# A change to a kernel

A Trainium2 kernel in Tile for eight cores. Each change is traced through the code before it is run; then its result is given, and at the end why.

## The inputs

From the reference program:

~~~python
kernel_name = 'mk_flamingo_gated_d1_seqx_r4_4b00b1'
~~~

The reference program's inputs, by name, type and shape, before any split over the cores:

~~~text
x: bfloat16 [8, 256, 512]
fside_S2_0: bfloat16 [256]
ctx_2048: bfloat16 [8, 256, 512]
g_xattn: bfloat16 [1]
g_ffn: bfloat16 [1]
L0_xattn_k: bfloat16 [32, 512]
L0_ffn_router_w: bfloat16 [512, 8]
L0_ffn_gate_w: bfloat16 [8, 512, 1024]
L0_ffn_up_w: bfloat16 [8, 512, 1024]
L0_ffn_down_w: bfloat16 [8, 1024, 512]
~~~

## The kernel

This version passes the check below.

~~~python
import concourse.bass as bass
import concourse.tile as tile
from concourse import mybir
from concourse.kernels.custom_comms.mesh import tile_mesh_einops_device
F32 = mybir.dt.float32
BF16 = mybir.dt.bfloat16
F16 = mybir.dt.float16
U32 = mybir.dt.uint32
I32 = mybir.dt.int32
ALU = mybir.AluOpType
ACTF = mybir.ActivationFunctionType
AX = mybir.AxisListType
ET = mybir.EngineType
SHARD = ("core_a", "core_b", "hbm")
GROUPS = [list(range(8))]
C = 64
EPS = 1e-5
def input_shard_spec():
    return {
        "x": (None, SHARD, None),
        "ctx_2048": (None, SHARD, None),
        "fside_S2_0": (SHARD,),
        "L0_xattn_k": (SHARD, None),
        "L0_ffn_gate_w": (SHARD, None, None),
        "L0_ffn_up_w": (SHARD, None, None),
        "L0_ffn_down_w": (SHARD, None, None),
    }
def bc(ap, axis, n):
    u = ap.unsqueeze(axis)
    shape = list(u.shape)
    shape[axis] = n
    return u.to_broadcast(shape)
def kernel(tc: tile.TileContext, ins: dict, outs: list) -> None:
    nc = tc.nc
    x, ctx = ins["x"], ins["ctx_2048"]
    kin, skip = ins["L0_xattn_k"], ins["fside_S2_0"]
    rw = ins["L0_ffn_router_w"]
    gw, uw, dw = ins["L0_ffn_gate_w"], ins["L0_ffn_up_w"], ins["L0_ffn_down_w"]
    out = outs[0]
    kpad = nc.dram_tensor("kpad", [1, 256], BF16, kind="Internal")
    with (
        tc.sbuf_pool(name="const", bufs=1) as cp,
        tc.sbuf_pool(name="big", bufs=1) as bp,
        tc.sbuf_pool(name="work", bufs=2) as wp,
    ):
        nc.scalar.preload_act_table(ACTF.Silu)
        zero = cp.tile([1, 128], BF16, name="zero")
        nc.vector.memset(zero[:], 0.0)
        hank = bp.tile([128, 4, 512], BF16, name="hank")
        xt = [bp.tile([128, 512], BF16, name=f"x{t}") for t in range(2)]
        ct = [bp.tile([128, 512], BF16, name=f"c{t}") for t in range(2)]
        gws = bp.tile([128, 4, 1024], BF16, name="gws")
        uws = bp.tile([128, 4, 1024], BF16, name="uws")
        dws = bp.tile([128, 8, 512], BF16, name="dws")
        skt = cp.tile([128, 2], BF16, name="skt")
        gg = cp.tile([128, 2], BF16, name="gg")
        rwb = cp.tile([128, 4, 8], BF16, name="rwb")
        def rows(src, t):
            return src[:, :, :].rearrange("b (t d) l -> t d b l", t=2)[1 - t]
        with tc.manual_schedule(engines={ET.SP}):
            nc.sync.dma_start(out=xt[0][:], in_=rows(x, 0))
            nc.sync.dma_start(
                out=hank[:, 2:4], in_=bass.AP(kin, 2 * 512 - 127, [[1, 128], [512, 2], [1, 512]])
            )
            nc.sync.dma_start(out=ct[0][:], in_=rows(ctx, 0))
            nc.sync.dma_start(out=xt[1][:], in_=rows(x, 1))
            nc.sync.dma_start(out=ct[1][:], in_=rows(ctx, 1))
            nc.sync.dma_start(out=kpad[:, 128:256], in_=kin[0:1, 0:128])
            nc.sync.dma_start(out=kpad[:, 0:128], in_=zero[:])
            nc.sync.dma_start(
                out=hank[:, 1], in_=bass.AP(kin, 512 - 127, [[1, 128], [1, 512]])
            )
            nc.sync.dma_start(
                out=hank[:, 0, 128:512], in_=bass.AP(kin, 1, [[1, 128], [1, 384]])
            )
            nc.sync.dma_start(
                out=rwb[:], in_=rw[:, :].rearrange("(k p) e -> p k e", p=128)
            )
            for t in range(2):
                nc.sync.dma_start(
                    out=skt[:, t : t + 1],
                    in_=bass.AP(skip, 16 * (1 - t), [[1, 16], [0, 8], [1, 1]]),
                )
            nc.sync.dma_start(
                out=gg[:, 0:1], in_=ins["g_xattn"][:].partition_broadcast(128)
            )
            nc.sync.dma_start(
                out=gg[:, 1:2], in_=ins["g_ffn"][:].partition_broadcast(128)
            )
            nc.sync.dma_start(
                out=hank[:, 0, 0:128], in_=bass.AP(kpad, 1, [[1, 128], [1, 128]])
            )
            nc.sync.dma_start(out=gws[:], in_=gw[0].rearrange("(k p) i -> p k i", p=128))
            nc.sync.dma_start(out=uws[:], in_=uw[0].rearrange("(k p) i -> p k i", p=128))
            nc.sync.dma_start(out=dws[:], in_=dw[0].rearrange("(k p) i -> p k i", p=128))
        ones = cp.tile([128, 128], BF16, name="ones")
        onesf = cp.tile([128, 128], F32, name="onesf")
        identb = cp.tile([128, 128], BF16, name="identb")
        identf = cp.tile([128, 128], F32, name="identf")
        identh = cp.tile([128, 128], F16, name="identh")
        flipb = cp.tile([128, 128], BF16, name="flipb")
        mhalf = cp.tile([128, 1], F32, name="mhalf")
        iq = cp.tile([128, 128], F32, name="iq")
        prow = cp.tile([128, 1], F32, name="prow")
        pint = cp.tile([128, 1], I32, name="pint")
        ustrict = cp.tile([128, 128], BF16, name="ustrict")
        slot = cp.tile([128, 512], F16, name="slot")
        iota8 = cp.tile([128, 8], F32, name="iota8")
        def sel(out_, in_, step, base, mult, op):
            nc.gpsimd.affine_select(
                out=out_[:], in_=in_[:], pattern=[[step, 128]], compare_op=op,
                fill=0.0, base=base, channel_multiplier=mult,
            )
        def iota(ap, pattern, mult):
            nc.gpsimd.iota(ap, pattern, base=0, channel_multiplier=mult,
                           allow_small_or_imprecise_dtypes=True)
        x2 = [bp.tile([128, 512], F32, name=f"x2_{t}") for t in range(2)]
        hh = [bp.tile([128, 512], F16, name=f"h_{t}") for t in range(2)]
        mask = [bp.tile([128, 8], BF16, name=f"mask{t}") for t in range(2)]
        xs = [bp.tile([128, 512], F32, name=f"xs{t}") for t in range(2)]
        Pm = [bp.tile([128, 512], F16, name=f"P{t}") for t in range(2)]
        toep = bp.tile([128, 4, 512], BF16, name="toep")
        kva = [bp.tile([128, 4, 2, 512], F16, name=f"kva{t}") for t in range(2)]
        kvb = [bp.tile([128, 4, 2, 512], F16, name=f"kvb{t}") for t in range(2)]
        cT = [bp.tile([128, 4, 128], BF16, name=f"cT{t}") for t in range(2)]
        va = [bp.tile([128, 4, 128], F16, name=f"va{t}") for t in range(2)]
        vb = [bp.tile([128, 4, 128], F16, name=f"vb{t}") for t in range(2)]
        v = [bp.tile([128, 512], F32, name=f"v{t}") for t in range(2)]
        st_a = [bp.tile([128, 6], F32, name=f"st_a{t}") for t in range(2)]
        st_b = [bp.tile([128, 4, 6], F32, name=f"st_b{t}") for t in range(2)]
        tg = cp.tile([128, 2], F32, name="tg")
        rwf = cp.tile([128, 4, 8], F32, name="rwf")
        blk = [cp.tile([128, 128], F32, name=f"blk{t}") for t in range(2)]
        x2T = [bp.tile([128, 4, 128], F32, name=f"x2T{t}") for t in range(2)]
        def norm_coeffs(mv, key):
            ve = bp.tile([128, 1], F32, name=f"ve{key}")
            rs = bp.tile([128, 1], F32, name=f"rs{key}")
            nb = bp.tile([128, 1], F32, name=f"nb{key}")
            nc.gpsimd.tensor_scalar(ve[:], mv[:, 1:2], EPS, None, ALU.add)
            nc.gpsimd.tensor_tensor(rs[:], ve[:], mhalf[:], ALU.pow)
            nc.gpsimd.tensor_tensor(nb[:], mv[:, 0:1], rs[:], ALU.mult)
            nc.gpsimd.tensor_scalar(nb[:], nb[:], -1.0, None, ALU.mult)
            return rs, nb
        with (
            tc.psum_pool(name="mm", bufs=4) as mm,
            tc.psum_pool(name="pt", bufs=2) as pt,
            tc.psum_pool(name="pa", bufs=1) as pa,
            tc.psum_pool(name="pr", bufs=1) as pr,
            tc.manual_schedule(engines={ET.PE, ET.DVE, ET.Activation, ET.Pool}),
        ):
            prods = {}
            def c_transpose(t):
                cps = pt.tile([128, 512], BF16, name="tp")
                for lt in range(4):
                    nc.tensor.transpose(
                        cps[:, lt * 128 : (lt + 1) * 128],
                        ct[t][:, lt * 128 : (lt + 1) * 128], identb[:],
                    )
                nc.scalar.copy(out=cT[t][:].rearrange("p a b -> p (a b)"), in_=cps[:])
            def norm(t):
                mv = bp.tile([128, 2], F32, name=f"mv{t}")
                nc.vector.bn_stats(st_a[t][:], xt[t][:])
                nc.vector.bn_aggr(mv[:], st_a[t][:])
                rs, nb = norm_coeffs(mv, f"a{t}")
                nc.scalar.activation(
                    v[t][:], xt[t][:], ACTF.Identity, bias=nb[:, 0:1], scale=rs[:, 0:1]
                )
            def split(t):
                vps = pt.tile([128, 512], F32, name="tp")
                for lt in range(4):
                    nc.tensor.transpose(
                        vps[:, lt * 128 : (lt + 1) * 128],
                        v[t][:, lt * 128 : (lt + 1) * 128], identf[:],
                    )
                va32 = wp.tile([128, 512], F32, name="va32")
                nc.vector.tensor_scalar(
                    va32[:].bitcast(U32), vps[:].bitcast(U32), 0xFFE00000, None,
                    ALU.bitwise_and,
                )
                nc.scalar.copy(out=va[t][:].rearrange("p a b -> p (a b)"), in_=va32[:])
                nc.vector.tensor_tensor(
                    vb[t][:].rearrange("p a b -> p (a b)"), vps[:], va32[:], ALU.subtract
                )
            def products(t, mt):
                for h2 in range(2):
                    cs = slice(h2 * 64, h2 * 64 + 64)
                    for dst, src in ((kva[t], va[t]), (kvb[t], vb[t])):
                        nc.vector.tensor_tensor(
                            dst[:, mt, h2].rearrange("p (i j b) -> p i j b", i=8, j=8),
                            bc(src[:, mt, cs].rearrange("p (i b) -> p i b", i=8), 2, 8),
                            bc(cT[t][:, mt, cs].rearrange("p (j b) -> p j b", j=8), 1, 8),
                            ALU.mult,
                        )
            def skip_term(t):
                w = wp.tile([128, 512], F32, name="w")
                nc.gpsimd.tensor_tensor(w[:], v[t][:], ct[t][:], ALU.mult)
                sps = pt.tile([128, 512], F32, name="tp")
                nc.tensor.matmul(sps[:], blk[t][:], w[:], start=True, stop=True)
                ss = wp.tile([128, 512], F32, name="ss")
                nc.scalar.copy(out=ss[:], in_=sps[:])
                nc.gpsimd.tensor_tensor(ss[:], ss[:], ct[t][:], ALU.mult)
                nc.gpsimd.tensor_add(out=xs[t][:], in0=ss[:], in1=xt[t][:])
            def flip(h):
                fp = pt.tile([128, 512], F32, name="tp")
                nc.tensor.matmul(fp[:], flipb[:], hank[:, h], start=True, stop=True)
                nc.scalar.copy(out=toep[:, h], in_=fp[:])
            def causal(ap, n):
                nc.gpsimd.affine_select(
                    out=ap, in_=ap, pattern=[[0, n], [1, 128]], compare_op=ALU.is_ge,
                    fill=0.0, base=-127, channel_multiplier=1,
                )
            def gates():
                nc.scalar.activation(tg[:], gg[:], ACTF.Tanh)
                h2p = cp.tile([128, 1], F32, name="h2p")
                nc.vector.tensor_scalar(h2p[:], prow[:], 64.0, 1000.0, ALU.is_ge, ALU.mult)
                nc.vector.tensor_scalar(pint[:], pint[:], 7, None, ALU.bitwise_and)
                pb = cp.tile([128, 1], F32, name="pb")
                nc.vector.tensor_tensor(pb[:], pint[:], h2p[:], ALU.add)
                for t in range(2):
                    sk = cp.tile([128, 1], F32, name=f"sk{t}")
                    nc.vector.tensor_tensor(sk[:], skt[:, t : t + 1], tg[:, 0:1], ALU.mult)
                    nc.vector.tensor_scalar(
                        blk[t][:], iq[:], pb[:, 0:1], sk[:, 0:1], ALU.is_equal, ALU.mult
                    )
                nc.vector.tensor_copy(out=rwf[:], in_=rwb[:])
                rps = pr.tile([128, 512], F32, name="r")
                for k in range(4):
                    nc.tensor.matmul(
                        rps[:, 0:8], onesf[:], rwf[:, k], start=(k == 0), stop=(k == 3)
                    )
                rmean = cp.tile([128, 8], F32, name="rmean")
                nc.vector.tensor_scalar(rmean[:], rps[:, 0:8], 1.0 / 512, None, ALU.mult)
                nc.vector.tensor_tensor(rwf[:], rwf[:], bc(rmean[:], 1, 4), ALU.subtract)
            def conv(t, lt):
                yps = []
                for h2 in range(2):
                    yp = mm.tile([128, 512], F32, name="mm")
                    n = 0
                    for mt in range(lt + 1):
                        d = lt - mt
                        for kv in (kva[t], kvb[t]):
                            nc.tensor.matmul(
                                yp[:], toep[:, 2 - 2 * t + h2, d * 128 : (d + 1) * 128],
                                kv[:, mt, h2], start=(n == 0), stop=(n == 2 * lt + 1),
                            )
                            n += 1
                    yps.append(yp)
                prods[t, lt] = yps
            def prod(t, lt):
                pr_ = wp.tile([128, 8, 2, 64], F32, name="prod")
                for h2 in range(2):
                    cs = slice(h2 * 64, h2 * 64 + 64)
                    nc.vector.tensor_tensor(
                        pr_[:, :, h2, :].rearrange("p i (j b) -> p i j b", j=8),
                        prods[t, lt][h2][:].rearrange("p (i j b) -> p i j b", i=8, j=8),
                        bc(cT[t][:, lt, cs].rearrange("p (i b) -> p i b", i=8), 2, 8),
                        ALU.mult,
                    )
                src, ni = pr_, 8
                if (t, lt) != (1, 3):
                    src, ni = wp.tile([128, 4, 2, 64], F32, name="half"), 4
                    nc.gpsimd.tensor_add(out=src[:], in0=pr_[:, 0:4], in1=pr_[:, 4:8])
                prods[t, lt] = (src, ni)
            def accum(t, lt):
                ls = slice(lt * 128, (lt + 1) * 128)
                src, ni = prods[t, lt]
                A = pa.tile([128, 128], F32, name="A")
                for i in range(ni):
                    nc.tensor.matmul(
                        A[:], src[:, i].rearrange("p a b -> p (a b)"), identf[:],
                        start=(i == 0), stop=(i == ni - 1), is_transpose=True,
                    )
                nc.vector.scalar_tensor_tensor(
                    x2[t][:, ls], A[:], tg[:, 0:1], xs[t][:, ls], ALU.mult, ALU.add
                )
            def stats(t, lt):
                ls = slice(lt * 128, (lt + 1) * 128)
                nc.vector.bn_stats(st_b[t][:, lt], x2[t][:, ls])
                tps = pt.tile([128, 128], F32, name="tp")
                nc.tensor.transpose(tps[:], x2[t][:, ls], identf[:])
                nc.scalar.copy(out=x2T[t][:, lt], in_=tps[:])
            def route(t):
                mv = bp.tile([128, 2], F32, name=f"mvy{t}")
                nc.vector.bn_aggr(mv[:], st_b[t][:].rearrange("p a b -> p (a b)"))
                rs, nb = norm_coeffs(mv, f"b{t}")
                lps = pr.tile([128, 512], F32, name="r")
                for lt in range(4):
                    nc.tensor.matmul(
                        lps[:, 0:8], x2T[t][:, lt], rwf[:, lt],
                        start=(lt == 0), stop=(lt == 3),
                    )
                mx = wp.tile([128, 8], F32, name="mx")
                ix = wp.tile([128, 8], U32, name="ix")
                nc.vector.max(out=mx[:], in_=lps[:, 0:8])
                nc.vector.max_index(out=ix[:], in_max=mx[:], in_values=lps[:, 0:8])
                nc.scalar.activation(
                    hh[t][:], x2[t][:], ACTF.Identity, bias=nb[:, 0:1], scale=rs[:, 0:1]
                )
                nc.vector.tensor_scalar(
                    mask[t][:], iota8[:], ix[:, 0:1], None, ALU.is_equal
                )
                pp = pr.tile([128, 512], F32, name="r")
                if t == 0:
                    nc.tensor.matmul(pp[:, 0:8], ustrict[:], mask[0][:], start=True, stop=True)
                else:
                    nc.tensor.matmul(pp[:, 0:8], ones[:], mask[0][:], start=True, stop=False)
                    nc.tensor.matmul(pp[:, 0:8], ustrict[:], mask[1][:], start=False, stop=True)
                pm = wp.tile([128, 8], F32, name="pm")
                pos = wp.tile([128, 1], F32, name="pos")
                nc.vector.tensor_tensor(pm[:], pp[:, 0:8], mask[t][:], ALU.mult)
                nc.vector.reduce_sum(out=pos[:], in_=pm[:], axis=AX.X)
                val = wp.tile([128, 1], F32, name="val")
                nc.vector.scalar_tensor_tensor(
                    val[:], ix[:, 0:1], float(C), pos[:], ALU.mult, ALU.add
                )
                nov = wp.tile([128, 1], F32, name="nov")
                nc.vector.tensor_scalar(nov[:], pos[:], C - 0.5, None, ALU.is_lt)
                nc.vector.tensor_scalar(
                    Pm[t][:], slot[:], val[:, 0:1], nov[:, 0:1], ALU.is_equal, ALU.mult
                )
            nc.vector.memset(ones[:], 1.0)
            nc.vector.memset(onesf[:], 1.0)
            nc.vector.memset(mhalf[:], -0.5)
            sel(flipb, ones, 1, -127, 1, ALU.is_equal)
            sel(identb, ones, -1, 0, 1, ALU.is_equal)
            sel(identf, onesf, -1, 0, 1, ALU.is_equal)
            norm(0)
            causal(hank[:, 2:4, 0:128], 2)
            c_transpose(0)
            flip(2)
            flip(3)
            split(0)
            products(0, 0)
            iota(iq[:], [[1000, 2], [0, 8], [1, 8]], 0)
            iota(prow[:], [[0, 1]], 1)
            nc.gpsimd.iota(pint[:], [[0, 1]], base=0, channel_multiplier=1)
            conv(0, 0)
            products(0, 1)
            norm(1)
            causal(hank[:, 1:2, 0:128], 1)
            conv(0, 1)
            c_transpose(1)
            prod(0, 0)
            gates()
            skip_term(0)
            products(0, 2)
            conv(0, 2)
            accum(0, 0)
            flip(1)
            flip(0)
            prod(0, 1)
            products(0, 3)
            sel(ustrict, ones, 1, 0, -1, ALU.is_gt)
            iota(iota8[:], [[1, 8]], 0)
            iota(slot[:], [[1, 512]], 0)
            nc.gpsimd.tensor_copy(out=identh[:], in_=identf[:])
            split(1)
            conv(0, 3)
            accum(0, 1)
            stats(0, 0)
            prod(0, 2)
            products(1, 0)
            conv(1, 0)
            accum(0, 2)
            stats(0, 1)
            prod(0, 3)
            products(1, 1)
            skip_term(1)
            conv(1, 1)
            accum(0, 3)
            stats(0, 2)
            prod(1, 0)
            products(1, 2)
            stats(0, 3)
            conv(1, 2)
            route(0)
            accum(1, 0)
            prod(1, 1)
            products(1, 3)
            conv(1, 3)
            accum(1, 1)
            stats(1, 0)
            prod(1, 2)
            accum(1, 2)
            stats(1, 1)
            prod(1, 3)
            accum(1, 3)
            stats(1, 2)
            stats(1, 3)
            route(1)
        hs = bp.tile([128, 8, 4, C], F16, name="hs")
        X = bp.tile([128, 8, 4, C], F16, name="X")
        with tc.psum_pool(name="pd", bufs=1) as pd:
            for kc in range(4):
                hp = pd.tile([128, 512], F32, name=f"hp{kc}")
                for t in range(2):
                    nc.tensor.matmul(
                        hp[:], hh[t][:, kc * 128 : (kc + 1) * 128], Pm[t][:],
                        start=(t == 0), stop=(t == 1),
                    )
                eng = nc.scalar.copy if kc % 2 else nc.vector.tensor_copy
                eng(out=hs[:, :, kc, :], in_=hp[:].rearrange("p (e c) -> p e c", e=8))
            PT = []
            for k in range(4):
                ptp = pd.tile([128, 256], F16, name=f"ptp{k}")
                for t in range(2):
                    nc.tensor.transpose(
                        ptp[:, t * 128 : (t + 1) * 128],
                        Pm[t][:, k::4],
                        identh[:],
                    )
                a = bp.tile([128, 256], BF16, name=f"PT{k}")
                nc.any.tensor_copy(out=a[:], in_=ptp[:])
                PT.append(a)
        flat = "p s k c -> p s (k c)"
        tile_mesh_einops_device(
            tc, X[:].rearrange(flat), hs[:].rearrange(flat),
            rearrange="R P S F -> S P R F", replica_groups=GROUPS,
        )
        ys = bp.tile([128, 4, 512], BF16, name="ys")
        with (
            tc.psum_pool(name="pg", bufs=2) as pg,
            tc.psum_pool(name="pyo", bufs=1) as pyo,
        ):
            Y = [pyo.tile([128, 512], F32, name=f"Y{k}") for k in range(4)]
            for ic in range(8):
                g = pg.tile([128, 512], F32, name="g")
                u = pg.tile([128, 512], F32, name="u")
                for dst, wt in ((g, gws), (u, uws)):
                    for kc in range(4):
                        nc.tensor.matmul(
                            dst[:], wt[:, kc, ic * 128 : (ic + 1) * 128], X[:, :, kc, :],
                            start=(kc == 0), stop=(kc == 3),
                        )
                sg = wp.tile([128, 512], F32, name="sg")
                nc.scalar.activation(sg[:], g[:], ACTF.Silu)
                act = wp.tile([128, 8, C], BF16, name="act")
                nc.vector.tensor_tensor(
                    act[:].rearrange("p a b -> p (a b)"), sg[:], u[:], ALU.mult
                )
                for k in range(4):
                    nc.tensor.matmul(
                        Y[k][:], act[:].rearrange("p a b -> p (a b)")[:, k::4], dws[:, ic, :],
                        start=(ic == 0), stop=(ic == 7),
                    )
            for k in range(4):
                eng = nc.scalar.copy if k % 2 else nc.vector.tensor_copy
                eng(out=ys[:, k, :], in_=Y[k][:])
        yr = bp.tile([128, 4, 512], BF16, name="yr")
        tile_mesh_einops_device(
            tc, yr[:].rearrange("p a b -> p (a b)"), ys[:].rearrange("p a b -> p (a b)"),
            rearrange="R (S p) f -> S (R p) f", replica_groups=GROUPS,
        )
        fin = bp.tile([128, 1024], BF16, name="fin")
        with tc.psum_pool(name="pu", bufs=2) as pu:
            for t in range(2):
                up = pu.tile([128, 512], F32, name="up")
                for k in range(4):
                    nc.tensor.matmul(
                        up[:], PT[k][:, t * 128 : (t + 1) * 128], yr[:, k, :],
                        start=(k == 0), stop=(k == 3),
                    )
                nc.vector.scalar_tensor_tensor(
                    fin[:, t * 512 : (t + 1) * 512], up[:], tg[:, 1:2], x2[t][:],
                    ALU.mult, ALU.add,
                )
        every = bp.tile([128, 8, 1024], BF16, name="every")
        tile_mesh_einops_device(
            tc, every[:], fin[:], repeat="R p f -> S p R f", replica_groups=GROUPS,
        )
        for r in range(8):
            for t in range(2):
                eng = nc.sync if t else nc.scalar
                eng.dma_start(
                    out=out[:, r * 32 + 16 - t * 16 : r * 32 + 32 - t * 16, :].rearrange(
                        "b d l -> d b l"
                    ),
                    in_=every[:, r, t * 512 : (t + 1) * 512],
                )
~~~

## The check

Each version is built for the chip and then run in the instruction-level simulator with its race detector on. The run must end, and the outputs must be finite and agree with the reference within bounds. A version can fail by a data race, a semaphore race, a deadlock, NaN or inf, wrong values, a read of memory that it has not written, or a refusal by the build. The simulator fills memory that was never written with NaN and refuses most reads of bytes that still belong to an earlier tile. Tile gives a tile its slot at its first write; tiles of one tag take their slots in the order in which the code first writes them, while other ready work may be reordered; a deadlock over slots is found when the kernel is built.

## Change 1, to the kernel above

~~~diff
--- before.py
+++ after.py
@@ -13,7 +13,12 @@
 ET = mybir.EngineType
 SHARD = ("core_a", "core_b", "hbm")
 GROUPS = [list(range(8))]
-C = 64
+K = 3
+C = 16 * K
+NS = 8 * C
+CAP = 192
+HC = CAP // 2
+W = 514
 EPS = 1e-5
 def input_shard_spec():
     return {
@@ -104,7 +109,7 @@
         prow = cp.tile([128, 1], F32, name="prow")
         pint = cp.tile([128, 1], I32, name="pint")
         ustrict = cp.tile([128, 128], BF16, name="ustrict")
-        slot = cp.tile([128, 512], F16, name="slot")
+        slot = cp.tile([128, NS], F16, name="slot")
         iota8 = cp.tile([128, 8], F32, name="iota8")
         def sel(out_, in_, step, base, mult, op):
             nc.gpsimd.affine_select(
@@ -118,7 +123,7 @@
         hh = [bp.tile([128, 512], F16, name=f"h_{t}") for t in range(2)]
         mask = [bp.tile([128, 8], BF16, name=f"mask{t}") for t in range(2)]
         xs = [bp.tile([128, 512], F32, name=f"xs{t}") for t in range(2)]
-        Pm = [bp.tile([128, 512], F16, name=f"P{t}") for t in range(2)]
+        Pm = [bp.tile([128, NS], F16, name=f"P{t}") for t in range(2)]
         toep = bp.tile([128, 4, 512], BF16, name="toep")
         kva = [bp.tile([128, 4, 2, 512], F16, name=f"kva{t}") for t in range(2)]
         kvb = [bp.tile([128, 4, 2, 512], F16, name=f"kvb{t}") for t in range(2)]
@@ -131,6 +136,17 @@
         tg = cp.tile([128, 2], F32, name="tg")
         rwf = cp.tile([128, 4, 8], F32, name="rwf")
         blk = [cp.tile([128, 128], F32, name=f"blk{t}") for t in range(2)]
+        hs = [bp.tile([128, K, W], F16, name=f"hs{t}") for t in range(2)]
+        X = [bp.tile([128, K, W], F16, name=f"X{t}") for t in range(2)]
+        OH = [bp.tile([128, K, CAP], F16, name=f"OH{t}") for t in range(2)]
+        OHT = [bp.tile([HC, 2, K * 128], BF16, name=f"OHT{t}") for t in range(2)]
+        PT = [bp.tile([128, K, 128], BF16, name=f"PT{t}") for t in range(2)]
+        xc = [bp.tile([128, 4, CAP], F16, name=f"xc{t}") for t in range(2)]
+        yc = [bp.tile([HC, 2, 512], BF16, name=f"yc{t}") for t in range(2)]
+        ys = [bp.tile([128, K, 512], BF16, name=f"ys{t}") for t in range(2)]
+        yr = [bp.tile([128, K, 512], BF16, name=f"yr{t}") for t in range(2)]
+        fin = [bp.tile([128, 512], BF16, name=f"fin{t}") for t in range(2)]
+        every = [bp.tile([128, 8, 512], BF16, name=f"every{t}") for t in range(2)]
         x2T = [bp.tile([128, 4, 128], F32, name=f"x2T{t}") for t in range(2)]
         def norm_coeffs(mv, key):
             ve = bp.tile([128, 1], F32, name=f"ve{key}")
@@ -138,8 +154,9 @@
             nb = bp.tile([128, 1], F32, name=f"nb{key}")
             nc.gpsimd.tensor_scalar(ve[:], mv[:, 1:2], EPS, None, ALU.add)
             nc.gpsimd.tensor_tensor(rs[:], ve[:], mhalf[:], ALU.pow)
-            nc.gpsimd.tensor_tensor(nb[:], mv[:, 0:1], rs[:], ALU.mult)
-            nc.gpsimd.tensor_scalar(nb[:], nb[:], -1.0, None, ALU.mult)
+            nc.vector.scalar_tensor_tensor(
+                nb[:], mv[:, 0:1], -1.0, rs[:], ALU.mult, ALU.mult
+            )
             return rs, nb
         with (
             tc.psum_pool(name="mm", bufs=4) as mm,
@@ -262,7 +279,6 @@
                     nc.gpsimd.tensor_add(out=src[:], in0=pr_[:, 0:4], in1=pr_[:, 4:8])
                 prods[t, lt] = (src, ni)
             def accum(t, lt):
-                ls = slice(lt * 128, (lt + 1) * 128)
                 src, ni = prods[t, lt]
                 A = pa.tile([128, 128], F32, name="A")
                 for i in range(ni):
@@ -270,41 +286,50 @@
                         A[:], src[:, i].rearrange("p a b -> p (a b)"), identf[:],
                         start=(i == 0), stop=(i == ni - 1), is_transpose=True,
                     )
+                prods[t, lt] = A
+            def resid(t, lt):
+                ls = slice(lt * 128, (lt + 1) * 128)
                 nc.vector.scalar_tensor_tensor(
-                    x2[t][:, ls], A[:], tg[:, 0:1], xs[t][:, ls], ALU.mult, ALU.add
-                )
-            def stats(t, lt):
+                    x2[t][:, ls], prods[t, lt][:], tg[:, 0:1], xs[t][:, ls],
+                    ALU.mult, ALU.add,
+                )
+                nc.vector.bn_stats(st_b[t][:, lt], x2[t][:, ls])
+            def x2_transpose(t, lt):
                 ls = slice(lt * 128, (lt + 1) * 128)
-                nc.vector.bn_stats(st_b[t][:, lt], x2[t][:, ls])
                 tps = pt.tile([128, 128], F32, name="tp")
                 nc.tensor.transpose(tps[:], x2[t][:, ls], identf[:])
                 nc.scalar.copy(out=x2T[t][:, lt], in_=tps[:])
-            def route(t):
+            def logits(t):
+                lps = pr.tile([128, 512], F32, name="r")
+                for lt in range(4):
+                    nc.tensor.matmul(
+                        lps[:, 0:8], x2T[t][:, lt], rwf[:, lt],
+                        start=(lt == 0), stop=(lt == 3),
+                    )
+                prods[t, "l"] = lps
+            def norm2(t):
                 mv = bp.tile([128, 2], F32, name=f"mvy{t}")
                 nc.vector.bn_aggr(mv[:], st_b[t][:].rearrange("p a b -> p (a b)"))
                 rs, nb = norm_coeffs(mv, f"b{t}")
-                lps = pr.tile([128, 512], F32, name="r")
-                for lt in range(4):
-                    nc.tensor.matmul(
-                        lps[:, 0:8], x2T[t][:, lt], rwf[:, lt],
-                        start=(lt == 0), stop=(lt == 3),
-                    )
+                nc.scalar.activation(
+                    hh[t][:], x2[t][:], ACTF.Identity, bias=nb[:, 0:1], scale=rs[:, 0:1]
+                )
+            def choose(t):
+                lps = prods[t, "l"]
                 mx = wp.tile([128, 8], F32, name="mx")
                 ix = wp.tile([128, 8], U32, name="ix")
                 nc.vector.max(out=mx[:], in_=lps[:, 0:8])
                 nc.vector.max_index(out=ix[:], in_max=mx[:], in_values=lps[:, 0:8])
-                nc.scalar.activation(
-                    hh[t][:], x2[t][:], ACTF.Identity, bias=nb[:, 0:1], scale=rs[:, 0:1]
-                )
                 nc.vector.tensor_scalar(
                     mask[t][:], iota8[:], ix[:, 0:1], None, ALU.is_equal
                 )
+                prods[t, "ix"] = ix
+            def rank(t):
                 pp = pr.tile([128, 512], F32, name="r")
-                if t == 0:
-                    nc.tensor.matmul(pp[:, 0:8], ustrict[:], mask[0][:], start=True, stop=True)
-                else:
-                    nc.tensor.matmul(pp[:, 0:8], ones[:], mask[0][:], start=True, stop=False)
-                    nc.tensor.matmul(pp[:, 0:8], ustrict[:], mask[1][:], start=False, stop=True)
+                nc.tensor.matmul(pp[:, 0:8], ustrict[:], mask[t][:], start=True, stop=True)
+                prods[t, "pp"] = pp
+            def place(t):
+                pp, ix = prods[t, "pp"], prods[t, "ix"]
                 pm = wp.tile([128, 8], F32, name="pm")
                 pos = wp.tile([128, 1], F32, name="pos")
                 nc.vector.tensor_tensor(pm[:], pp[:, 0:8], mask[t][:], ALU.mult)
@@ -318,162 +343,249 @@
                 nc.vector.tensor_scalar(
                     Pm[t][:], slot[:], val[:, 0:1], nov[:, 0:1], ALU.is_equal, ALU.mult
                 )
+            def dispatch(t):
+                vp = pr.tile([128, 512], F32, name="r")
+                for k in range(K):
+                    hp = mm.tile([128, 512], F32, name="mm")
+                    nc.tensor.matmul(hp[:], Pm[t][:, k::K], hh[t][:], start=True, stop=True)
+                    nc.tensor.matmul(
+                        vp[:, k : k + 1], Pm[t][:, k::K], ones[:, 0:1], start=True, stop=True
+                    )
+                    eng = nc.vector.tensor_copy if k == 1 else nc.scalar.copy
+                    eng(out=hs[t][:, k, 0:512], in_=hp[:])
+                nc.vector.tensor_copy(out=hs[t][:, :, 512], in_=vp[:, 0:K])
+                flat = "p k c -> p (k c)"
+                tile_mesh_einops_device(
+                    tc, X[t][:].rearrange(flat), hs[t][:].rearrange(flat),
+                    rearrange="R (S p) f -> S (R p) f", replica_groups=GROUPS,
+                )
+            def inverse(t):
+                ptp = pt.tile([128, K, 128], F16, name="tp")
+                for k in range(K):
+                    nc.tensor.transpose(ptp[:, k], Pm[t][:, k::K], identh[:])
+                nc.scalar.copy(out=PT[t][:], in_=ptp[:])
+            def compact(t):
+                pp = pr.tile([128, 512], F32, name="r")
+                nc.tensor.matmul(
+                    pp[:, 0:K], ustrict[:], X[t][:, :, 512], start=True, stop=False
+                )
+                for k in range(1, K):
+                    nc.tensor.matmul(
+                        pp[:, k:K], ones[:], X[t][:, 0 : K - k, 512],
+                        start=False, stop=(k == K - 1),
+                    )
+                rp = wp.tile([128, K], F32, name="rp")
+                vf = wp.tile([128, K], F32, name="vf")
+                nc.vector.tensor_copy(out=vf[:], in_=X[t][:, :, 512])
+                nc.vector.tensor_copy(out=rp[:], in_=pp[:, 0:K])
+                for k in range(K):
+                    nc.vector.tensor_scalar(
+                        OH[t][:, k], slot[:, 0:CAP], rp[:, k : k + 1], vf[:, k : k + 1],
+                        ALU.is_equal, ALU.mult,
+                    )
+                for c in range(2):
+                    xp = mm.tile([128, 2, CAP], F32, name="mm")
+                    for j in range(2):
+                        kc = 2 * c + j
+                        for k in range(K):
+                            nc.tensor.matmul(
+                                xp[:, j], X[t][:, k, kc * 128 : (kc + 1) * 128], OH[t][:, k],
+                                start=(k == 0), stop=(k == K - 1),
+                            )
+                    eng = nc.vector.tensor_copy if c else nc.scalar.copy
+                    eng(out=xc[t][:, 2 * c : 2 * c + 2], in_=xp[:])
+            def expand_prep(t):
+                for c in range(2):
+                    op = pt.tile([HC, K * 128], F16, name="tp")
+                    for k in range(K):
+                        nc.tensor.transpose(
+                            op[:, k * 128 : (k + 1) * 128],
+                            OH[t][:, k, c * HC : (c + 1) * HC], identh[:],
+                        )
+                    eng = nc.vector.tensor_copy if c else nc.scalar.copy
+                    eng(out=OHT[t][:, c], in_=op[:])
+            acts = {}
+            def gate_up(t, ic):
+                gu = mm.tile([128, 2, CAP], F32, name="mm")
+                for n, wt in enumerate((gws, uws)):
+                    for kc in range(4):
+                        nc.tensor.matmul(
+                            gu[:, n], wt[:, kc, ic * 128 : (ic + 1) * 128], xc[t][:, kc],
+                            start=(kc == 0), stop=(kc == 3),
+                        )
+                sg = wp.tile([128, CAP], F32, name="sg")
+                nc.scalar.activation(sg[:], gu[:, 0], ACTF.Silu)
+                act = wp.tile([128, CAP], BF16, name="act", bufs=3)
+                nc.vector.tensor_tensor(act[:], sg[:], gu[:, 1], ALU.mult)
+                acts[t, ic] = act
+            def down(t, ic):
+                if ic == 0:
+                    acts[t] = [mm.tile([HC, 512], F32, name="mm") for _ in range(2)]
+                for c in range(2):
+                    nc.tensor.matmul(
+                        acts[t][c][:], acts[t, ic][:, c * HC : (c + 1) * HC], dws[:, ic],
+                        start=(ic == 0), stop=(ic == 7),
+                    )
+            def expand(t):
+                for c in range(2):
+                    eng = nc.vector.tensor_copy if c else nc.scalar.copy
+                    eng(out=yc[t][:, c], in_=acts[t][c][:])
+                for k in range(K):
+                    yp = mm.tile([128, 512], F32, name="mm")
+                    for c in range(2):
+                        nc.tensor.matmul(
+                            yp[:], OHT[t][:, c, k * 128 : (k + 1) * 128], yc[t][:, c],
+                            start=(c == 0), stop=(c == 1),
+                        )
+                    eng = nc.vector.tensor_copy if k == 1 else nc.scalar.copy
+                    eng(out=ys[t][:, k], in_=yp[:])
+                flat = "p k c -> p (k c)"
+                tile_mesh_einops_device(
+                    tc, yr[t][:].rearrange(flat), ys[t][:].rearrange(flat),
+                    rearrange="R (S p) f -> S (R p) f", replica_groups=GROUPS,
+                )
+            def finish(t):
+                up = mm.tile([128, 512], F32, name="mm")
+                for k in range(K):
+                    nc.tensor.matmul(
+                        up[:], PT[t][:, k], yr[t][:, k], start=(k == 0), stop=(k == K - 1)
+                    )
+                nc.vector.scalar_tensor_tensor(
+                    fin[t][:], up[:], tg[:, 1:2], x2[t][:], ALU.mult, ALU.add
+                )
+                tile_mesh_einops_device(
+                    tc, every[t][:], fin[t][:], repeat="R p f -> S p R f",
+                    replica_groups=GROUPS,
+                )
+                for r in range(8):
+                    lo = r * 32 + 16 - t * 16
+                    nc.sync.dma_start(
+                        out=out[:, lo : lo + 16, :].rearrange("b d l -> d b l"),
+                        in_=every[t][:, r],
+                    )
+            def warm(n):
+                wps = mm.tile([128, 512], F32, name="mm")
+                for _ in range(n):
+                    nc.tensor.matmul(wps[:], ones[:], wz[:], start=True, stop=True)
             nc.vector.memset(ones[:], 1.0)
+            wz = cp.tile([128, 512], BF16, name="wz")
+            nc.vector.memset(wz[:], 0.0)
             nc.vector.memset(onesf[:], 1.0)
             nc.vector.memset(mhalf[:], -0.5)
+            warm(6)
             sel(flipb, ones, 1, -127, 1, ALU.is_equal)
             sel(identb, ones, -1, 0, 1, ALU.is_equal)
             sel(identf, onesf, -1, 0, 1, ALU.is_equal)
             norm(0)
+            c_transpose(0)
+            warm(2)
             causal(hank[:, 2:4, 0:128], 2)
-            c_transpose(0)
             flip(2)
             flip(3)
             split(0)
-            products(0, 0)
             iota(iq[:], [[1000, 2], [0, 8], [1, 8]], 0)
             iota(prow[:], [[0, 1]], 1)
             nc.gpsimd.iota(pint[:], [[0, 1]], base=0, channel_multiplier=1)
+            products(0, 0)
+            products(0, 1)
             conv(0, 0)
-            products(0, 1)
-            norm(1)
-            causal(hank[:, 1:2, 0:128], 1)
             conv(0, 1)
             c_transpose(1)
             prod(0, 0)
+            norm(1)
+            products(0, 2)
+            conv(0, 2)
+            causal(hank[:, 1:2, 0:128], 1)
             gates()
             skip_term(0)
-            products(0, 2)
-            conv(0, 2)
+            prod(0, 1)
             accum(0, 0)
+            split(1)
+            products(0, 3)
+            conv(0, 3)
+            sel(ustrict, ones, 1, 0, -1, ALU.is_gt)
+            iota(iota8[:], [[1, 8]], 0)
+            for t in range(2):
+                nc.gpsimd.memset(hs[t][:, :, 513], 0.0)
+            iota(slot[:], [[1, NS]], 0)
+            nc.gpsimd.tensor_copy(out=identh[:], in_=identf[:])
+            prod(0, 2)
+            resid(0, 0)
+            accum(0, 1)
             flip(1)
             flip(0)
-            prod(0, 1)
-            products(0, 3)
-            sel(ustrict, ones, 1, 0, -1, ALU.is_gt)
-            iota(iota8[:], [[1, 8]], 0)
-            iota(slot[:], [[1, 512]], 0)
-            nc.gpsimd.tensor_copy(out=identh[:], in_=identf[:])
-            split(1)
-            conv(0, 3)
-            accum(0, 1)
-            stats(0, 0)
-            prod(0, 2)
             products(1, 0)
             conv(1, 0)
+            x2_transpose(0, 0)
+            prod(0, 3)
+            resid(0, 1)
             accum(0, 2)
-            stats(0, 1)
-            prod(0, 3)
             products(1, 1)
-            skip_term(1)
             conv(1, 1)
+            x2_transpose(0, 1)
+            resid(0, 2)
             accum(0, 3)
-            stats(0, 2)
             prod(1, 0)
             products(1, 2)
-            stats(0, 3)
+            resid(0, 3)
             conv(1, 2)
-            route(0)
+            skip_term(1)
+            x2_transpose(0, 2)
+            x2_transpose(0, 3)
+            logits(0)
             accum(1, 0)
             prod(1, 1)
+            norm2(0)
+            choose(0)
             products(1, 3)
+            rank(0)
+            place(0)
             conv(1, 3)
+            resid(1, 0)
             accum(1, 1)
-            stats(1, 0)
             prod(1, 2)
+            dispatch(0)
+            x2_transpose(1, 0)
+            resid(1, 1)
             accum(1, 2)
-            stats(1, 1)
+            x2_transpose(1, 1)
             prod(1, 3)
+            inverse(0)
+            resid(1, 2)
+            compact(0)
             accum(1, 3)
-            stats(1, 2)
-            stats(1, 3)
-            route(1)
-        hs = bp.tile([128, 8, 4, C], F16, name="hs")
-        X = bp.tile([128, 8, 4, C], F16, name="X")
-        with tc.psum_pool(name="pd", bufs=1) as pd:
-            for kc in range(4):
-                hp = pd.tile([128, 512], F32, name=f"hp{kc}")
-                for t in range(2):
-                    nc.tensor.matmul(
-                        hp[:], hh[t][:, kc * 128 : (kc + 1) * 128], Pm[t][:],
-                        start=(t == 0), stop=(t == 1),
-                    )
-                eng = nc.scalar.copy if kc % 2 else nc.vector.tensor_copy
-                eng(out=hs[:, :, kc, :], in_=hp[:].rearrange("p (e c) -> p e c", e=8))
-            PT = []
-            for k in range(4):
-                ptp = pd.tile([128, 256], F16, name=f"ptp{k}")
-                for t in range(2):
-                    nc.tensor.transpose(
-                        ptp[:, t * 128 : (t + 1) * 128],
-                        Pm[t][:, k::4],
-                        identh[:],
-                    )
-                a = bp.tile([128, 256], BF16, name=f"PT{k}")
-                nc.any.tensor_copy(out=a[:], in_=ptp[:])
-                PT.append(a)
-        flat = "p s k c -> p s (k c)"
-        tile_mesh_einops_device(
-            tc, X[:].rearrange(flat), hs[:].rearrange(flat),
-            rearrange="R P S F -> S P R F", replica_groups=GROUPS,
-        )
-        ys = bp.tile([128, 4, 512], BF16, name="ys")
-        with (
-            tc.psum_pool(name="pg", bufs=2) as pg,
-            tc.psum_pool(name="pyo", bufs=1) as pyo,
-        ):
-            Y = [pyo.tile([128, 512], F32, name=f"Y{k}") for k in range(4)]
+            x2_transpose(1, 2)
+            gate_up(0, 0)
+            resid(1, 3)
+            gate_up(0, 1)
+            x2_transpose(1, 3)
+            logits(1)
+            norm2(1)
+            choose(1)
+            down(0, 0)
+            rank(1)
+            gate_up(0, 2)
+            place(1)
+            down(0, 1)
+            gate_up(0, 3)
+            dispatch(1)
+            down(0, 2)
+            expand_prep(0)
+            for ic in range(4, 8):
+                gate_up(0, ic)
+                down(0, ic - 1)
+            inverse(1)
+            down(0, 7)
+            expand(0)
+            compact(1)
             for ic in range(8):
-                g = pg.tile([128, 512], F32, name="g")
-                u = pg.tile([128, 512], F32, name="u")
-                for dst, wt in ((g, gws), (u, uws)):
-                    for kc in range(4):
-                        nc.tensor.matmul(
-                            dst[:], wt[:, kc, ic * 128 : (ic + 1) * 128], X[:, :, kc, :],
-                            start=(kc == 0), stop=(kc == 3),
-                        )
-                sg = wp.tile([128, 512], F32, name="sg")
-                nc.scalar.activation(sg[:], g[:], ACTF.Silu)
-                act = wp.tile([128, 8, C], BF16, name="act")
-                nc.vector.tensor_tensor(
-                    act[:].rearrange("p a b -> p (a b)"), sg[:], u[:], ALU.mult
-                )
-                for k in range(4):
-                    nc.tensor.matmul(
-                        Y[k][:], act[:].rearrange("p a b -> p (a b)")[:, k::4], dws[:, ic, :],
-                        start=(ic == 0), stop=(ic == 7),
-                    )
-            for k in range(4):
-                eng = nc.scalar.copy if k % 2 else nc.vector.tensor_copy
-                eng(out=ys[:, k, :], in_=Y[k][:])
-        yr = bp.tile([128, 4, 512], BF16, name="yr")
-        tile_mesh_einops_device(
-            tc, yr[:].rearrange("p a b -> p (a b)"), ys[:].rearrange("p a b -> p (a b)"),
-            rearrange="R (S p) f -> S (R p) f", replica_groups=GROUPS,
-        )
-        fin = bp.tile([128, 1024], BF16, name="fin")
-        with tc.psum_pool(name="pu", bufs=2) as pu:
-            for t in range(2):
-                up = pu.tile([128, 512], F32, name="up")
-                for k in range(4):
-                    nc.tensor.matmul(
-                        up[:], PT[k][:, t * 128 : (t + 1) * 128], yr[:, k, :],
-                        start=(k == 0), stop=(k == 3),
-                    )
-                nc.vector.scalar_tensor_tensor(
-                    fin[:, t * 512 : (t + 1) * 512], up[:], tg[:, 1:2], x2[t][:],
-                    ALU.mult, ALU.add,
-                )
-        every = bp.tile([128, 8, 1024], BF16, name="every")
-        tile_mesh_einops_device(
-            tc, every[:], fin[:], repeat="R p f -> S p R f", replica_groups=GROUPS,
-        )
-        for r in range(8):
-            for t in range(2):
-                eng = nc.sync if t else nc.scalar
-                eng.dma_start(
-                    out=out[:, r * 32 + 16 - t * 16 : r * 32 + 32 - t * 16, :].rearrange(
-                        "b d l -> d b l"
-                    ),
-                    in_=every[:, r, t * 512 : (t + 1) * 512],
-                )
+                gate_up(1, ic)
+                if ic:
+                    down(1, ic - 1)
+                if ic == 2:
+                    expand_prep(1)
+                if ic == 5:
+                    finish(0)
+            down(1, 7)
+            expand(1)
+            finish(1)
~~~

### Trace

1. The diff in order.
- Constants: K=3, C=48, NS=384, CAP=192, HC=96, W=514.
- `slot` and `Pm` shrink to 384 columns.
- New per-half `bp` tiles: hs, X, OH, OHT, PT, xc, yc, ys, yr, fin, every.
- `norm_coeffs`: `nb` moves from Pool to DVE.
- `accum`/`stats`/`route` become accum, resid, x2_transpose, logits, norm2, choose, rank, place; tags "A", "tp", "r".
- New dispatch, inverse, compact, expand_prep, gate_up, down, expand, finish, warm; tags "mm", "r", "tp", "act".
- The issue order is rewritten and the three later PSUM pools go; the exchanges now run inside the manual schedule, six of them.

2. PSUM space. mm 4, pt 2, pa 1, pr 1 make 8 banks, the whole of PSUM. The largest new tiles, such as `acts`, are 512 x 4 = 2048 bytes; `xp` and `gu` are 2 x 192 x 4 = 1536 bytes. Each fits one 2 KiB bank.

3. Do the "mm" slots starve? conv(0,0) and conv(0,1) take four. prod(0,0) frees two before conv(0,2); prod(0,1) precedes conv(0,3), prod(0,2) conv(1,0), prod(0,3) conv(1,1), prod(1,0) conv(1,2), prod(1,1) conv(1,3). prod(1,2) frees two before dispatch(0) cycles three `hp`. After `down(0, 0)`, `acts[0]` holds two until expand(0); gate_up(0,2..7) and the three `hp` of dispatch(1) cycle through the other two. In the last loop `acts[1]` holds two while gate_up and `up` of finish(0) use the rest. Slots come from a pool of free ones, so the long-lived pair does not stall later tiles. Every evacuation that frees a slot the next tile needs stands ahead, on its own queue, of anything depending on that tile.

4. Tag "A", one slot: the order is accum(0,0), resid(0,0), accum(0,1), resid(0,1), and so on to accum(1,3), resid(1,3); each resid precedes the next accum. Tag "r", one slot: rps, lps(0) read in choose(0), pp in place(0), vp, pp of compact(0), lps(1), pp in place(1), vp, pp. logits(1) follows compact(0), so the reads never wrap. "half" has two slots: prod(0,2) needs accum(0,0), which is earlier; prod(0,3) needs accum(0,1), also earlier, and its resid(0,0) is ahead on DVE. No cycle.

5. Does `start=True` destroy a neighbour? In dispatch, `vp[:, k : k + 1]` starts three times in one bank. The Trainium skill's PSUM page says first_mm clears bits and leaves data, and each column is a single matmul. In `gu` and `xp`, the group at index 0 ends before index 1 starts. In compact, one start covers columns 0 to 2; k=1 adds to 1:3 and k=2 to 2:3, where the bits are set. Column 2 gets its own prefix plus totals of columns 1 and 0. The matmul with the last stop writes only column 2, but the same page gives last_mm no effect on hardware. Sums are right.

6. Bank conflicts: `sg` reads gu[:,0] on ScalarE and DVE reads gu[:,1] in the same bank. The DVE multiply takes `sg` as input, so it follows. Other new tiles have one evacuating engine each.

7. Slot arithmetic. val = 48e + pos; `Pm[t][:, k::K]` has 128 columns, slot = 3p + k, so p = 16e + pos//3. Expert e owns partitions 16e..16e+15, which is what `"R (S p) f -> S (R p) f"` sends to core e. For e=7, pos=47: slot 383, p=127, k=2. The return exchange restores partition 16e + p at the source. `PT[t][:, k]` is [slot, token], so finish contracts slots into tokens. `rank` is per half, consistent with per-half buffers; f16 holds integers up to 383 exactly.

8. Compaction: rp is the count of valid slots before (k, p), OH[slot, rp] is one where valid. xp = X.T @ OH is [feature, 192], matching `gws` rows kc*128+p. down takes 96 act columns against dws, giving [96,512]; OHT[:, c] is [96, 384], and yp sums c=0,1 back to 128 slots. Empty columns are zero, and silu(0)*0 is zero. Shapes hold.

9. Does capacity drop tokens? Per core and half, 128 tokens go to eight experts, mean 16, limit 48. Per expert and half the mean is 128, limit 192. Earlier the limit was 64 for a mean of 32. The drawn router is not printed, so a skew above 1.5 times the mean cannot be excluded, yet balanced draws lie several deviations inside.

10. Unwritten reads? hs columns 0..511 come from `hp`, 512 from `vp`, 513 from `nc.gpsimd.memset(hs[t][:, :, 513], 0.0)` for both halves before dispatch. So all 1542 elements exchanged are written. `wz` is memset before warm(6). slot, iota8, ustrict, identh precede rank, place and inverse. blk comes from gates ahead of skip_term(0); flip(1), flip(0) precede conv(1,0); skip_term(1) precedes resid(1,0).

11. Legality: GpSimd touches only SBUF. Two-byte PSUM writes are only transposes of 128 columns, even and aligned. Mixed f16/bf16 matmuls are the kind conv ran, toep with kva. `nb` on DVE takes mv, -1.0 and rs. The act tile with `bufs=3` has at most two live: gate_up(0,3) needs act 0 freed, and `down(0, 0)` is earlier.

12. SBUF: the old persistent tiles are about 95 KB, the new ones about 57 KB, work about 27 KB, const about 5 KB: near 185 KB against roughly 208 KiB, not close.

13. Cross-queue cycles: accum(1,3) sits after compact(0) on PE, which waits for exchange 0. That exchange needs only dispatch(0) on every core. finish(0) waits for yr[0], which needs expand(0) everywhere, issued earlier. The helper's own semaphores are not printed, so overlap of its calls cannot be judged further; buffers are distinct per half and call.

14. Weighing: no certain fault appears. The riskiest new access is the exchange of hs including its padding column, closed by the Pool memset and `vp` copy. Residual risk is the 192-column capacity and the unseen helper inside a manual schedule. The forecast is that it passes.

Verdict before the run: it passes the check (chance of passing: 77 in 100).

### Result

The version passed the check.

## Why change 1 passed

A near version deadlocked:

~~~text
concourse.bass_interp.DeadlockException: Deadlock detected!
Tile mm_587 (needed by I-588, InstMatmult from kernel.py::350) is waiting for a slot of tag 'mm' (without tag= or offset=, a tile's tag is its name) of pool 'mm' (bufs=4); all of that tag's slots are held by mm_489, mm_496, mm_561, mm_570.
If the tiles on a line above must be live at the same time, raise bufs= for their tag or give some of them another tag.
Core 0, ins I-589, InstMatmult from kernel.py::351 deadlocked waiting for instruction I-588, InstMatmult from kernel.py::350 to start in instruction I-589
[cut]
~~~

From that version to this one:

~~~diff
--- before.py
+++ after.py
@@ -19,5 +19,5 @@
 CAP = 192
 HC = CAP // 2
-W = 520
+W = 514
 EPS = 1e-5
 def input_shard_spec():
@@ -506,4 +506,6 @@
             sel(ustrict, ones, 1, 0, -1, ALU.is_gt)
             iota(iota8[:], [[1, 8]], 0)
+            for t in range(2):
+                nc.gpsimd.memset(hs[t][:, :, 513], 0.0)
             iota(slot[:], [[1, NS]], 0)
             nc.gpsimd.tensor_copy(out=identh[:], in_=identf[:])
@@ -542,7 +544,7 @@
             resid(1, 0)
             accum(1, 1)
+            prod(1, 2)
             dispatch(0)
             x2_transpose(1, 0)
-            prod(1, 2)
             resid(1, 1)
             accum(1, 2)
~~~

It holds because two of the four slots of tag `mm` can be recycled when `dispatch(0)` asks for three `hp` tiles; the pair of conv(1,3) stays live until `prod(1, 3)`. conv(0,0) through conv(1,3) write sixteen `yp` tiles in pairs. With four slots, conv(1,2) and conv(1,3) fill the tag until a prod reads a pair. In this version `prod(1, 2)` stands directly before `dispatch(0)`, so two slots come free and the three `hp` cycle through them, each freed by its copy into `hs[t][:, k, 0:512]`.

In the near version `prod(1, 2)` stood after `dispatch(0)` and `x2_transpose(1, 0)`. The message shows the result: `mm_587`, needed by matmul I-588, waits while `mm_489, mm_496, mm_561, mm_570` hold all four slots. The message does not name their lines, but by the order of the code they are the `yp` pairs of conv(1,2) and conv(1,3): every earlier pair has been read by a prod that stands before `dispatch(0)`. Their readers, `prod(1, 2)` and `prod(1, 3)`, came later on DVE. DVE runs in written order there and reaches the `hp` and `vp` copies of `dispatch(0)` first; those wait for PE, and PE waits for a slot.

The deciding rule follows from the code and the message: in a manual schedule that lists their engine, when all slots of the tag are held, the readers that free a slot must stand, on their own queue, ahead of anything that waits for the work that needs it. The change of `W` and the memset of column 513 play no part in slots.

On a chip. No chip run of this version is shown, and a pass in the simulator leaves that open.

The trace in hindsight. The forecast was right. Step 3 decided it: "prod(1,2) frees two before dispatch(0) cycles three `hp`" is the very order the near version lacked. It did not count that conv(1,2) and conv(1,3) otherwise hold all four slots at that point.

False: step 1, "the three later PSUM pools go"; four go, `pd`, `pg`, `pyo` and `pu`, which does not touch the verdict. In step 12 "const about 5 KB" is low: with `wz` it is about 6 KB, still far from the limit. Step 4, "logits(1) follows compact(0), so the reads never wrap", is sound. Step 11, "gate_up(0,3) needs act 0 freed, and `down(0, 0)` is earlier", holds. 

Step 9 rested on a guess about the unprinted router draw and step 13 on the unprinted exchange helper; the pass shows that neither made the check fail on the simulated inputs.

To carry over. When work inside a manual schedule is reordered, count the live tiles of each tag at every new allocation and check that the reader freeing a slot is issued, on its own queue, before anything that waits for that allocation.
